# A change to a kernel

A Trainium2 kernel in raw Bass. Each change is traced through the code before it is run; then its result is given, and at the end why.

## The inputs

The reference program's inputs, by name, type and shape:

~~~text
x: float32 [8, 112, 256]
ctx_768: float32 [8, 375, 192]
g_xattn: float32 [1]
g_ffn: float32 [1]
L0_xattn_Wq: float32 [256, 256]
L0_xattn_bq: float32 [256]
L0_xattn_Wk: float32 [192, 256]
L0_xattn_bk: float32 [256]
L0_xattn_Wv: float32 [192, 256]
L0_xattn_bv: float32 [256]
L0_xattn_Wo: float32 [256, 256]
L0_xattn_bo: float32 [256]
L0_ffn_wg: float32 [256, 8]
L0_ffn_W: float32 [8, 256, 256]
L0_ffn_b: float32 [8, 256]
~~~

## The kernel

This version passes the check below. Parts that the changes do not touch are left out, as marked.

~~~python
from contextlib import ExitStack
import numpy as np
import concourse.bass as bass
from concourse import mybir
F32 = mybir.dt.float32
BF16 = mybir.dt.bfloat16
I32 = mybir.dt.int32
ALU = mybir.AluOpType
ACT = mybir.ActivationFunctionType
AX = mybir.AxisListType
B, NQ, D = 8, 112, 256
NK, DC = 375, 192
H, HD = 16, 16
E, CAP = 8, 112
SLOTS = E * CAP
EPS = 1e-5
SCALE = HD ** -0.5
REST = DC - 128
CHUNKS = [(0, 128), (128, 128), (256, NK - 256)]
NCH = len(CHUNKS)
G = H // 4
UNITS = G * NCH
K_PART = (0, 0, 0, 1, 1, 2)
Q_PART = (0, 1, 2, 0, 1, 0)
STEP = 8
MAXROW = len(K_PART)
TWO_ONES = float(np.array([0x3F803F80], np.uint32).view(np.float32)[0])
FAR = 4096
KR = 3
VR = 2
TURN = 12
S_AT = 0
HEADS = ((0,), (1,), (2,), (3, 4), (5, 6), (7, 8), (9,), (10,), (11,), (12,), (13,), (14, 15))
K_AT, K_STEPS = -12, 3
KE_AT = (-10, -9)
KSPLIT_AT = (-9, -8)
LAY_AT = -7
V_AT, V_STEPS = 6, 5
VE_AT = (10, 11)
V_LATE = 6
SPLITMAX_AT, MAXT_AT, MROW_AT = 12, 13, 14
T_AT, PV_AT = 17, 18
XBO_AT = 22
NORM_AT, WO_AT, ADD_AT = (30, 31, 32), 33, 34
LN_AT, X2T_AT, LG_AT = 36, 39, 40
END = TURN * (B - 1) + PV_AT + UNITS
QG = ((0, 1), (1, 3), (3, 6), (6, 8))
GATHERED = 6
ROUTE0_AT, PLACE0_AT, ASSIGN0_AT = 101, 102, 102
SCAT_AT = (102, 103, 104, 108, 109, 110)
LN6_AT = 107
ROW = 2 * D + 2
X1, GATE, TOKEN = D, 2 * D, 2 * D + 1
def at(s, offset, length=TURN):
    b, n = divmod(s - offset, TURN)
    return (b, n) if 0 <= b < B and n < length else None
def v_at(s, offset, length):
    found = at(s, offset, length)
    if found and found[0] == B - 1:
        found = None
    late = at(s, offset + V_LATE, length)
    return late if late and late[0] == B - 1 else found
def v_block(c, h):
    return (8 + h, 32 + h, h if h < 8 else 16 + h)[c]
def build(nc, x, ctx, gx, gf, wq, wk, wv, bqkv, wo, bo, wg, wT, be, out):
    slots = nc.dram_tensor("slots", (SLOTS, ROW), F32).ap()
    out_rows = out.rearrange("b n d -> (b n) d")
    out_v = out.rearrange("b n d -> n b d")
    with ExitStack() as stack:
        def sb(name, shape, dt=F32):
            return stack.enter_context(nc.sbuf_tensor(name, shape, dt))
        def sem(name):
            return stack.enter_context(nc.semaphore(name))
        wq_sb = sb("wq_sb", [128, 2, D])
        wk_sb = sb("wk_sb", [128, 2, D])
        wv_sb = sb("wv_sb", [128, 2, D])
# ... lines 77 to 86 left out
        before = sb("before", [NQ, NQ], BF16)
# ... lines 88 to 92 left out
        ctx_sb = sb("ctx_sb", [128, B, 2, NK])
# ... lines 94 to 104 left out
        half = sb("half", [NQ, B])
# ... lines 106 to 114 left out
        v_sb = sb("v_sb", [128, VR, NCH * H, 32])
# ... lines 116 to 118 left out
        mrows = sb("mrows", [3 * H, NQ], BF16)
# ... lines 120 to 149 left out
        sc = [stack.enter_context(nc.psum_tensor(f"sc{i}", [128, 512], F32)) for i in range(2)]
        stp = [stack.enter_context(nc.psum_tensor(f"stp{i}", [128, 512], F32)) for i in range(2)]
        pj = [stack.enter_context(nc.psum_tensor(f"pj{i}", [128, 512], F32)) for i in range(2)]
        pv = stack.enter_context(nc.psum_tensor("pv", [128, 512], F32))
        misc = stack.enter_context(nc.psum_tensor("misc", [128, 512], F32))
# ... lines 155 to 160 left out
        s_wv = sem("wv_loaded")
        s_wo = sem("wo_loaded")
        s_wg = sem("wg_loaded")
        s_wT = sem("experts_loaded")
        s_be = sem("expert_biases_loaded")
        s_be8 = sem("expert_bias_rows_loaded")
        s_ctx = [sem(f"ctx_{n}_loaded") for n in ("0", "1", "2", "3", "4_to_7")]
        s_tanh = sem("tanh_ready")
        s_bvw = sem("bv_widened")
        s_bvo = sem("bv_through_wo_in_psum")
        s_bvt = sem("bv_through_wo_taken")
        s_tbo = sem("bo_times_tanh_ready")
        s_xbo = sem("bo_added_to_x")
# ... lines 174 to 178 left out
        s_vones = sem("v_ones_ready")
# ... lines 180 to 183 left out
        s_xn = sem("xn_ready")
# ... lines 185 to 194 left out
        s_kf = sem("k_copied")
# ... lines 196 to 200 left out
        s_ve = sem("v_ready")
# ... lines 202 to 205 left out
        s_mrows = sem("max_rows_ready")
        s_mrow = sem("max_rows_laid")
# ... lines 208 to 251 left out
            def __init__(self, eng, s):
                self.eng, self.s, self.n = eng, s, 0
            def __call__(self, ins):
                self.n += 1
                ins.then_inc(self.s, 1)
                self.eng.wait_ge(self.s, self.n)
        def group_of(b):
            return [g for g, (lo, hi) in enumerate(QG) if lo <= b < hi][0]
        def q_heads(b):
            lo, hi = QG[group_of(b)]
            return q6[:, H * lo * NQ:H * hi * NQ].rearrange("p (h n) -> p h n", h=H)\
                [:, :, (b - lo) * NQ:(b - lo + 1) * NQ]
        def q_half(g, m):
            lo, hi = QG[g]
            return slice((2 * lo + m * (hi - lo)) * NQ, (2 * lo + (m + 1) * (hi - lo)) * NQ)
        def ctx_of(b):
            return min(b, 4)
        block = stack.enter_context(nc.Block())
        @block.sync
        def _(sp):
            def load_ctx(n, lo, hi):
                sp.dma_start(ctx_sb[:, lo:hi, :, :], ctx[:, lo:hi, :, :]).then_inc(s_ctx[n], 16)
            def lay_q(g, parts=(0, 1, 2)):
                lo, hi = QG[g]
                sp.wait_ge(s_qzero[g], 1)
                for part, ready in ((0, s_qhi), (1, s_qmid), (2, s_qlo)):
                    if part in parts:
                        sp.wait_ge(ready, 2 * (g + 1))
                        for j in range(len(Q_PART)):
                            if Q_PART[j] == part:
                                sp.dma_start(q6[j:128:STEP, H * lo * NQ:H * hi * NQ],
                                             parts_q[:, part, 2 * lo * NQ:2 * hi * NQ]).then_inc(s_qlaid[g], 16)
            def lay_k(b):
                if b >= KR:
                    sp.wait_ge(s_st, UNITS * (b - KR + 1))
                else:
                    sp.wait_ge(s_kones[b], 1)
                for part, ready in ((0, s_khi), (1, s_kmid), (2, s_klo)):
                    sp.wait_ge(ready, 2 * (b + 1))
                    for j in range(len(K_PART)):
                        if K_PART[j] == part:
                            sp.dma_start(k6_flat[j:128:STEP, b % KR, 0:H * NK],
                                         parts_k[:, b % 2, part, :, :].rearrange("p m n -> p (m n)"))\
                              .then_inc(s_klaid[b % 2], 16)
            def load_expert(e):
                sp.dma_start(wT_sb[:, e, :, :], wT[:, e, :, :]).then_inc(s_wT, 16)
            load_ctx(0, 0, 1)
            sp.wait_ge(s_x[0], 16)
            sp.dma_start(x_sb[:, 1:3, :], x[:, 1:3, :]).then_inc(s_x[1], 16)
            load_ctx(1, 1, 2)
            sp.dma_start(x_sb[:, 3:B, :], x[:, 3:B, :]).then_inc(s_x[2], 16)
            lay_k(0)
            lay_q(0, parts=(2,))
            lay_k(1)
            load_ctx(2, 2, 3)
            lay_q(1)
            for s in range(END):
                if found := at(s, MROW_AT, 1):
                    b, _ = found
                    sp.wait_ge(s_mrows, b + 1)
                    sp.dma_start(q_heads(b)[MAXROW:MAXROW + 3 * STEP:STEP, :, :], mrows[:, :])\
                      .then_inc(s_mrow, 16)
                if s == MROW_AT:
                    load_ctx(3, 3, 4)
                    sp.dma_start(wo_sb[:, :, :], wo).then_inc(s_wo, 16)
                    sp.dma_start(bo_sb[:, :], bo.partition_broadcast(NQ)).then_inc(s_bo, 16)
                    sp.dma_start(wg_sb[:, :, :], wg).then_inc(s_wg, 16)
                    lay_q(2)
                    load_ctx(4, 4, 8)
                if (found := at(s, LAY_AT, 1)) and found[0] > 1:
                    lay_k(found[0])
                if s == 18:
                    lay_q(3)
                if s == 30:
                    sp.wait_ge(s_empty, 1)
                    for e in range(E):
                        sp.dma_start(slots[e * CAP:(e + 1) * CAP, :], empty[:, :]).then_inc(s_cleared, 16)
                if s in (32, 44, 56, 68):
                    for e in range((s - 32) // 6, (s - 32) // 6 + 2):
                        load_expert(e)
                if s == 90:
                    sp.wait_ge(s_st, UNITS * 6)
                    sp.dma_start(be_sb, be.partition_broadcast(CAP)).then_inc(s_be, 16)
                    sp.dma_start(be8[:, :], be).then_inc(s_be8, 16)
                if s == 96:
                    sp.wait_ge(s_x1, GATHERED)
                    sp.dma_start(out_v[:, 0:GATHERED, :], rows[:, 0:GATHERED, X1:X1 + D]).then_inc(s_outx, 16)
            sp.wait_ge(s_scat, 16 * GATHERED)
            for e in range(E):
                sp.dma_start(xin[:, e, :], slots[e * CAP:(e + 1) * CAP, :]).then_inc(s_xin[e], 16)
            for t in range(2):
                sp.wait_ge(s_densed, 4 * (t + 1))
                sp.dma_start(out[GATHERED + t, :, :], last[:, t, :]).then_inc(s_outl, 16)
        @block.tensor
        def _(pe):
            def turn_xn(g):
                lo, hi = QG[g]
                if g < len(QG) - 1:
                    pe.wait_ge(s_xn, hi)
                else:
                    pe.wait_ge(s_xn3, hi - lo)
                for c, bank in ((0, misc), (1, pv)):
                    for b in range(lo, hi):
                        mm = pe.transpose(bank[:, (b - lo) * NQ:(b - lo + 1) * NQ],
                                          xn[:, b, c * 128:(c + 1) * 128], ident[0:NQ, 0:NQ])
                    mm.then_inc(s_xnT, 1)
            def project_q(g, m):
                lo, hi = QG[g]
                if m == 0:
                    pe.wait_ge(s_xnTe, 2 * (g + 1))
                if g > 0:
                    pe.wait_ge(s_qrest, 2 * g)
                for c in range(2):
                    mm = pe.matmul(stp[m][:, 0:(hi - lo) * NQ], wq_sb[:, c, m * 128:(m + 1) * 128],
                                   xnT[:, c, lo * NQ:hi * NQ], start=(c == 0), stop=(c == 1))
                mm.then_inc(s_q, 1)
            def project_k(b, n):
                if n == 0:
                    pe.wait_ge(s_ctx[ctx_of(b)], 16)
                if n < 2:
                    if b == 1:
                        pe.wait_ge(s_krest, n + 1)
                    if b >= 2:
                        pe.wait_ge(s_ve, 2 * (b - 2) + n + 1)
                    pe.matmul(pj[n][:, 0:NK], wk_sb[:, 0, n * 128:(n + 1) * 128],
                              ctx_sb[:, b, 0, :], start=True, stop=False)
                else:
                    for m in range(2):
                        rows_in = slice(m * REST, (m + 1) * REST)
                        pe.matmul(pj[m][:, 0:NK], wk_sb[rows_in, 1, m * 128:(m + 1) * 128],
                                  ctx_sb[rows_in, b, 1, :], start=False, stop=True,
                                  tile_position=(m * REST, 0)).then_inc(s_k, 1)
            def project_v(b, n):
                def keys(c, rows_in, part):
                    k0, kn = CHUNKS[c]
                    return ctx_sb[rows_in, b, part, k0:k0 + kn]
                half = D // 2
                kn = CHUNKS[2][1]
                if n < 2:
                    newest = min(b + 1, B - 1)
                    pe.wait_ge(s_kf, 2 * (newest - 1) + n + 1)
                    pe.matmul(pj[n][:, half:half + D], keys(n, slice(0, 128), 0), wv_sb[:, 0, :],
                              start=True, stop=False)
                if n == 2:
                    for c in range(2):
                        rows_in = slice(c * REST, (c + 1) * REST)
                        pe.matmul(pj[c][:, half:half + D], keys(c, rows_in, 1), wv_sb[rows_in, 1, :],
                                  start=False, stop=True, tile_position=(c * REST, 0))
                if n == 3:
                    for c in range(2):
                        pe.matmul(pj[c][0:kn, 0:half], keys(2, slice(0, 128), 0),
                                  wv_sb[:, 0, c * half:(c + 1) * half], start=True, stop=False)
                if n == 4:
                    for c in range(2):
                        rows_in = slice(c * REST, (c + 1) * REST)
                        pe.matmul(pj[c][0:kn, 0:half], keys(2, rows_in, 1),
                                  wv_sb[rows_in, 1, c * half:(c + 1) * half], start=False, stop=True,
                                  tile_position=(c * REST, 0)).then_inc(s_v, 1)
            def scores(b, h):
                if h == 0:
                    pe.wait_ge(s_klaid[b % 2], 16 * len(K_PART) * (b // 2 + 1))
                    for g, (lo, _) in enumerate(QG):
                        if b == lo:
                            pe.wait_ge(s_qlaid[g], 16 * len(Q_PART))
                if H * b + h >= 2:
                    pe.wait_ge(s_max, H * b + h - 1)
                pe.matmul(sc[h % 2][0:NQ, 0:NK], q_heads(b)[:, h, :], k6_flat[:, b % KR, h * NK:(h + 1) * NK],
                          start=True, stop=True).then_inc(s_sc, 1)
            def scores_T(b, n):
                g, c = divmod(n, NCH)
                if n == 0:
                    pe.wait_ge(s_mrow, 16 * (b + 1))
                if b == 0 and n == 0:
                    pe.wait_ge(s_qrest, 2 * len(QG))
                for j in range(4):
                    h = 4 * g + j
                    k0 = h * NK + CHUNKS[c][0]
                    mm = pe.matmul(stp[n % 2][:, j * NQ:(j + 1) * NQ],
                                   k6_flat[:, b % KR, k0:k0 + 128], q_heads(b)[:, h, :],
                                   start=True, stop=True)
                mm.then_inc(s_st, 1)
            def probs_v(b, n):
                g, c = divmod(n, NCH)
                kn = CHUNKS[c][1]
                if n == 0:
                    pe.wait_ge(s_ve, 2 * b + 2)
                if n == 0 and b > 0:
                    pe.wait_ge(s_pvt, b)
                if n == 0 and b == 0:
                    pe.wait_ge(s_vones, 1)
                pe.wait_ge(s_p, UNITS * b + n + 1)
                for j in range(4):
# ... lines 444 to 449 left out
            def turn_bv():
                pe.wait_ge(s_wo, 16)
                pe.wait_ge(s_bvw, 1)
                pe.wait_ge(s_mrows, 1)
                for g in range(2):
                    mm = pe.matmul(misc[0:NQ, 0:D], bv_wide[:, g, :], wo_sb[:, g, :],
                                   start=(g == 0), stop=(g == 1))
                mm.then_inc(s_bvo, 1)
# ... lines 458 to 524 left out
            def turn_share(t):
                pe.wait_ge(s_share, t + 1)
                pe.transpose((stp, sc)[t][0][0:E, 0:NQ], share[:, t, :], ident[0:NQ, 0:NQ])\
                  .then_inc(s_shareT, 1)
# ... lines 529 to 560 left out
            pe.wait_ge(s_wq, 16)
            for m in range(2):
                project_q(0, m)
            for n in range(K_STEPS):
                project_k(1, n)
            turn_xn(1)
            for m in range(2):
                project_q(1, m)
            for s in range(END):
                if (found := at(s, T_AT)):
                    scores_T(*found)
                if (found := at(s, S_AT)):
                    for h in HEADS[found[1]][:1]:
                        scores(found[0], h)
                if (found := at(s, K_AT, K_STEPS)) and found[0] > 1:
                    project_k(*found)
                if (found := v_at(s, V_AT, V_STEPS)):
                    if found == (0, 0):
                        pe.wait_ge(s_wv, 16)
                    project_v(*found)
                if s in (1, 12):
                    turn_xn(2 if s == 1 else 3)
                if s in (4, 5):
                    project_q(2, s - 4)
                if s in (14, 15):
                    project_q(3, s - 14)
                if (found := at(s, S_AT)):
                    for h in HEADS[found[1]][1:]:
                        scores(found[0], h)
                if found := at(s, WO_AT, 1):
                    through_wo(found[0])
                if found := at(s, MAXT_AT, 1):
# ... lines 593 to 632 left out
        def _(act):
            act.dma_start(x_sb[:, 0, :], x[:, 0, :]).then_inc(s_x[0], 16)
            act.dma_start(bqkv_sb[:, :], bqkv).then_inc(s_bias, 16)
            act.dma_start(wk_sb[:, :, :], wk).then_inc(s_wk, 16)
            act.dma_start(wq_sb[:, :, :], wq).then_inc(s_wq, 16)
            def leave(dst, src, signal):
                nc.scalar.activation(dst, src, ACT.Copy).then_inc(signal, 1)
            def k_hi(b, m):
                act.wait_ge(s_k, 2 * b + m + 1)
                if b >= 2 and m == 0:
                    act.wait_ge(s_klaid[b % 2], 16 * len(K_PART) * (b // 2))
                nc.scalar.activation(parts_k[:, b % 2, 0, m, :], pj[m][:, 0:NK], ACT.Identity,
                                     bias=bk_sb[:, m:m + 1]).then_inc(s_khi, 1)
            def k_copy(b, m):
                if b >= 3:
                    act.wait_ge(s_klo, 2 * (b - 2) + m + 1)
                nc.scalar.activation(kf[:, b % 2, m, :], pj[m][:, 0:NK], ACT.Identity,
                                     bias=bk_sb[:, m:m + 1]).then_inc(s_kf, 1)
            def k_mid(b, m):
                act.wait_ge(s_krest, 2 * b + m + 1)
                leave(parts_k[:, b % 2, 1, m, :], kf[:, b % 2, m, :], s_kmid)
            def leave_xnT(g):
                lo, hi = QG[g]
                for c, bank in ((0, misc), (1, pv)):
                    act.wait_ge(s_xnT, 2 * g + c + 1)
                    leave(xnT[:, c, lo * NQ:hi * NQ], bank[:, 0:(hi - lo) * NQ], s_xnTe)
            def q_hi(g, m):
                lo, hi = QG[g]
                act.wait_ge(s_q, 2 * g + m + 1)
                nc.scalar.activation(parts_q[:, 0, q_half(g, m)], stp[m][:, 0:(hi - lo) * NQ],
                                     ACT.Identity, bias=bq_sb[:, m:m + 1]).then_inc(s_qhi, 1)
            def q_mid(g, m):
                act.wait_ge(s_qrest, 2 * g + m + 1)
                leave(parts_q[:, 1, q_half(g, m)], rest_q[:, q_half(g, m)], s_qmid)
            def leave_v(b, c):
                act.wait_ge(s_v, 2 * b + 2)
                leave(v_sb[:, b % VR, 24 * c:24 * c + 24, 0:HD],
                      pj[c][:, 0:24 * HD].rearrange("p (k d) -> p k d", d=HD), s_ve)
            def leave_x2T(b):
                act.wait_ge(s_x2T, b + 1)
                leave(x2T[:, b % 2, :, :].rearrange("p c n -> p (c n)"), misc[:, 0:2 * NQ], s_x2Te)
            def leave_logits(b):
                act.wait_ge(s_lg, b + 1)
                leave(lg[:, b, :], misc[0:NQ, 256:256 + E], s_lge)
            def router_exp(n, lo, hi):
                act.wait_ge(s_shift, n + 1)
                nc.scalar.activation(expd[:, lo:hi, :], shifted[:, lo:hi, :], ACT.Exp)\
                    .then_inc(s_exp, 1)
            act.wait_ge(s_qzero[0], 1)
            nc.scalar.activation(table[:, :], q6[:, 0:1], ACT.Tanh).then_inc(s_table, 1)
            zero_q = q6[:, :].bitcast(F32)
            def zeros_in_q(g):
                for b in range(*QG[g]):
                    ins = nc.scalar.activation(zero_q[:, H * b * NQ // 2:H * (b + 1) * NQ // 2],
                                               zero_q[:, 0:H * NQ // 2], ACT.Copy)
                ins.then_inc(s_qzero[g], 1)
            zeros_in_q(1)
            act.dma_start(wv_sb[:, :, :], wv).then_inc(s_wv, 16)
            for n, g in enumerate((gx, gf)):
                act.dma_start(gate_sb[:, n:n + 1], g.partition_broadcast(NQ)).then_inc(s_gate, 16)
            zeros_in_q(2)
            leave_xnT(0)
            act.wait_ge(s_bias, 16)
            for m in range(2):
                k_hi(0, m)
            for m in range(2):
                k_mid(0, m)
            def lay_first_q(part):
                for j in range(len(Q_PART)):
                    if Q_PART[j] == part:
                        act.dma_start(q6[j:128:STEP, 0:H * NQ], parts_q[:, part, 0:2 * NQ])\
                           .then_inc(s_qlaid[0], 16)
            for m in range(2):
                q_hi(0, m)
            act.wait_ge(s_qzero[0], 1)
            act.wait_ge(s_qhi, 2)
            lay_first_q(0)
            for m in range(2):
                q_mid(0, m)
            act.wait_ge(s_qmid, 2)
            lay_first_q(1)
            for m in range(2):
                k_hi(1, m)
                k_copy(1, m)
            leave_xnT(1)
            for m in range(2):
                q_hi(1, m)
            for m in range(2):
                q_mid(1, m)
            act.wait_ge(s_gate, 32)
            nc.scalar.activation(tanh_sb[:, :], gate_sb[:, :], ACT.Tanh).then_inc(s_tanh, 1)
            for s in range(END):
                if found := at(s, T_AT):
                    b, n = found
                    kn = CHUNKS[n % NCH][1]
                    act.wait_ge(s_st, UNITS * b + n + 1)
                    nc.scalar.activation(prob[0:kn, n % 3, :], stp[n % 2][0:kn, 0:4 * NQ],
                                         ACT.Exp, scale=SCALE).then_inc(s_p, 1)
                for m in range(2):
                    if (found := at(s, KE_AT[m], 1)) and found[0] > 1:
                        k_hi(found[0], m)
                        k_copy(found[0], m)
                for c in range(2):
                    if found := v_at(s, VE_AT[c], 1):
                        leave_v(found[0], c)
                if s in (1, 12):
                    leave_xnT(2 if s == 1 else 3)
                if s in (5, 15):
                    for m in range(2):
                        q_hi(2 if s == 5 else 3, m)
                if s in (6, 16):
                    for m in range(2):
                        q_mid(2 if s == 6 else 3, m)
                if found := at(s, MAXT_AT, 1):
                    b, _ = found
                    act.wait_ge(s_mT, b + 1)
                    if b > 0:
                        act.wait_ge(s_mrow, 16 * b)
                    leave(mrows[:, :], misc[0:3 * H, 0:NQ], s_mrows)
                if found := at(s, X2T_AT, 1):
                    leave_x2T(found[0])
                if found := at(s, LG_AT, 1):
                    leave_logits(found[0])
                if s == ROUTE0_AT:
                    router_exp(0, 0, GATHERED)
            def leave_shareT(t):
                act.wait_ge(s_shareT, t + 1)
                leave(shareT[:, t, :], (stp, sc)[t][0][0:E, 0:NQ], s_shareTe)
            def leave_xinT(e):
                act.wait_ge(s_xinT, e + 1)
                leave(xinT[:, e, :, :].rearrange("p c n -> p (c n)"), stp[e % 2][:, 0:2 * CAP], s_xinTe)
            router_exp(1, GATHERED, GATHERED + 1)
# ... lines 765 to 774 left out
        def _(dve):
            link = Chain(dve, s_chain)
            def statistics(lo, hi):
                for b in range(lo, hi):
                    link(nc.vector.bn_stats(st1[:, b, :], x_sb[:, b, :]))
                for b in range(lo, hi):
                    ins = nc.vector.bn_aggr(mv1[:, b, :], st1[:, b, :])
                ins.then_inc(s_stat, 1)
            def normalise(lo, hi):
                dve.wait_ge(s_rstd, group_of(lo) + 1)
                for b in range(lo, hi):
                    nc.vector.tensor_scalar(xn[:, b, :], x_sb[:, b, :], mv1[:, b, 0:1], rs1[:, b:b + 1],
                                            ALU.subtract, ALU.mult).then_inc(s_xn, 1)
            def k_rest(b, m):
                dve.wait_ge(s_khi, 2 * b + m + 1)
                nc.vector.scalar_tensor_tensor(kf[:, b % 2, m, :], pj[m][:, 0:NK], bk_sb[:, m:m + 1],
                                               parts_k[:, b % 2, 0, m, :], ALU.add, ALU.subtract)\
                    .then_inc(s_krest, 1)
            def k_lo(b, m):
                dve.wait_ge(s_kmid, 2 * b + m + 1)
                nc.vector.tensor_tensor(parts_k[:, b % 2, 2, m, :], kf[:, b % 2, m, :],
                                        parts_k[:, b % 2, 1, m, :], ALU.subtract).then_inc(s_klo, 1)
            def q_rest(g, m):
                lo, hi = QG[g]
                dve.wait_ge(s_qhi, 2 * g + m + 1)
                nc.vector.scalar_tensor_tensor(rest_q[:, q_half(g, m)], stp[m][:, 0:(hi - lo) * NQ],
                                               bq_sb[:, m:m + 1], parts_q[:, 0, q_half(g, m)],
                                               ALU.add, ALU.subtract).then_inc(s_qrest, 1)
            def take_max(b, h):
                dve.wait_ge(s_sc, H * b + h + 1)
                if b >= 2 and h == 0:
                    dve.wait_ge(s_mp, b - 1)
                nc.vector.tensor_reduce(nmax[:, b % 2, h:h + 1], sc[h % 2][0:NQ, 0:NK], axis=AX.X,
                                        op=ALU.max, negate=True).then_inc(s_max, 1)
            turned = pvT[:, :].rearrange("p (k i) -> p k i", i=32)
            def turn_pv(b):
                dve.wait_ge(s_pv, b + 1)
                nc.vector.transpose(pvT[:, :], pv[:, 0:G * NQ]).then_inc(s_pvt, 1)
                dve.wait_ge(s_pvt, b + 1)
                link(nc.vector.reciprocal(rden[:, :], turned[:, :, HD]))
# ... lines 815 to 820 left out
            def turn_back(b):
                if b > 0:
                    dve.wait_ge(s_op, b)
                nc.vector.transpose(onorm[:, :, :].rearrange("p g n -> p (g n)"), onT[:, :])\
                    .then_inc(s_on, 1)
# ... lines 826 to 834 left out
            def normalise_2(b):
                dve.wait_ge(s_rstd2, b + 1)
                nc.vector.tensor_scalar(rows[:, b, 0:D], rows[:, b, X1:X1 + D], mv2[:, b, 0:1],
                                        rs2[:, b:b + 1], ALU.subtract, ALU.mult).then_inc(s_xn2, 1)
# ... lines 839 to 889 left out
            def take_bias(t):
                dve.wait_ge(s_beT, t + 1)
                nc.vector.tensor_tensor(last[:, t, :], (stp, sc)[t][1][0:NQ, 0:D],
                                        rows[:, GATHERED + t, X1:X1 + D], ALU.add).then_inc(s_beTe, 1)
                dve.wait_ge(s_beTe, t + 1)
# ... lines 895 to 911 left out
            nc.vector.tensor_copy(ident_b[:, :], ident[0:NQ, 0:NQ]).then_inc(s_identb, 1)
            dve.wait_ge(s_x[0], 16)
            statistics(0, 1)
            normalise(0, 1)
            dve.wait_ge(s_x[1], 16)
            statistics(1, 3)
            normalise(1, 3)
            dve.wait_ge(s_bias, 16)
            for m in range(2):
                k_rest(0, m)
            for m in range(2):
                k_lo(0, m)
            for m in range(2):
                q_rest(0, m)
            dve.wait_ge(s_x[2], 16)
            statistics(3, 6)
            statistics(6, 8)
            normalise(3, 6)
            for m in range(2):
                q_rest(1, m)
            for s in range(END):
                if found := at(s, NORM_AT[0], 1):
                    turn_pv(found[0])
                if found := at(s, NORM_AT[1], 1):
                    divide(found[0])
                if found := at(s, NORM_AT[2], 1):
                    turn_back(found[0])
                if found := at(s, ADD_AT, 1):
                    add_x(found[0])
                if s == LN6_AT:
                    normalise_2(GATHERED)
                if found := at(s, S_AT):
                    for h in HEADS[found[1]]:
                        take_max(found[0], h)
                if s in (5, 15):
                    for m in range(2):
                        q_rest(2 if s == 5 else 3, m)
                if s == 14:
                    nc.vector.tensor_copy(bv_wide[:, :, :], bv_sb.unsqueeze(2).to_broadcast([128, 2, NQ]))\
                        .then_inc(s_bvw, 1)
                if s == 20:
                    dve.wait_ge(s_tanh, 1)
                    dve.wait_ge(s_bo, 16)
# ... lines 955 to 998 left out
        def _(pool):
            link = Chain(pool, s_pchain)
            def rstd(g):
                lo, hi = QG[g]
                pool.wait_ge(s_stat, g + 1)
                link(nc.gpsimd.tensor_scalar(ve1[:, lo:hi], mv1[:, lo:hi, 1], EPS, None, ALU.add))
                nc.gpsimd.tensor_tensor(rs1[:, lo:hi], ve1[:, lo:hi], half[:, lo:hi], ALU.pow)\
                    .then_inc(s_rstd, 1)
            def normalise(lo, hi):
                pool.wait_ge(s_rstd, group_of(lo) + 1)
                for b in range(lo, hi):
                    nc.gpsimd.tensor_scalar(xn[:, b, :], x_sb[:, b, :], mv1[:, b, 0:1], rs1[:, b:b + 1],
                                            ALU.subtract, ALU.mult).then_inc(s_xn3, 1)
            def rstd_2(b):
                pool.wait_ge(s_stat2, b + 1)
                link(nc.gpsimd.tensor_scalar(ve2[:, b:b + 1], mv2[:, b:b + 1, 1], EPS, None, ALU.add))
                nc.gpsimd.tensor_tensor(rs2[:, b:b + 1], ve2[:, b:b + 1], half[:, b:b + 1], ALU.pow)\
                    .then_inc(s_rstd2, 1)
            def normalise_2(b):
                pool.wait_ge(s_rstd2, b + 1)
                nc.gpsimd.tensor_scalar(rows[:, b, 0:D], rows[:, b, X1:X1 + D], mv2[:, b, 0:1],
                                        rs2[:, b:b + 1], ALU.subtract, ALU.mult).then_inc(s_xn2, 1)
            def k_lo(b, m):
                pool.wait_ge(s_kmid, 2 * b + m + 1)
                nc.gpsimd.tensor_tensor(parts_k[:, b % 2, 2, m, :], kf[:, b % 2, m, :],
                                        parts_k[:, b % 2, 1, m, :], ALU.subtract).then_inc(s_klo, 1)
            def k_split(b, m):
                pool.wait_ge(s_kf, 2 * (b - 1) + m + 1)
                pool.wait_ge(s_khi, 2 * b + m + 1)
                nc.gpsimd.tensor_tensor(kf[:, b % 2, m, :], kf[:, b % 2, m, :],
                                        parts_k[:, b % 2, 0, m, :], ALU.subtract).then_inc(s_krest, 1)
                pool.wait_ge(s_krest, 2 * b + m + 1)
                nc.gpsimd.tensor_copy(parts_k[:, b % 2, 1, m, :], kf[:, b % 2, m, :]).then_inc(s_kmid, 1)
                k_lo(b, m)
            def q_lo(g, m):
                pool.wait_ge(s_qmid, 2 * g + m + 1)
                nc.gpsimd.tensor_tensor(parts_q[:, 2, q_half(g, m)], rest_q[:, q_half(g, m)],
                                        parts_q[:, 1, q_half(g, m)], ALU.subtract).then_inc(s_qlo, 1)
            def split_max(b):
                top = nmax[:, b % 2, :]
                pool.wait_ge(s_max, H * (b + 1))
                if b > 0:
                    pool.wait_ge(s_mT, b)
                link(nc.gpsimd.tensor_copy(mparts[:, 0, :], top))
                link(nc.gpsimd.tensor_tensor(mrest[:, :], top, mparts[:, 0, :], ALU.subtract))
# ... lines 1044 to 1046 left out
            def scatter(b):
                nc.gpsimd.indirect_dma_start(
                    slots, bass.IndirectOffsetOnAxis(ap=slot[:, b:b + 1], axis=0), rows[:, b, :],
                    None, bounds_check=SLOTS - 1, oob_is_err=False).then_inc(s_scat, 16)
            link(nc.gpsimd.memset(ident[:, :], 0.0))
            nc.gpsimd.affine_select(out=ident[:, :], in_=ident[:, :], compare_op=ALU.not_equal,
# ... lines 1053 to 1056 left out
            def ones_in_k(r):
                for lo, hi in ((0, 1000), (1000, 2000), (2000, 3008)):
                    ins = nc.gpsimd.memset(k6_flat[:, r, :].bitcast(F32)[:, lo:hi], TWO_ONES)
                ins.then_inc(s_kones[r], 1)
            def zeros_in_q(g):
                for b in range(*QG[g]):
                    ins = nc.gpsimd.memset(zero_q[:, H * b * NQ // 2:H * (b + 1) * NQ // 2], 0.0)
                ins.then_inc(s_qzero[g], 1)
            ones_in_k(0)
            rstd(0)
            pool.wait_ge(s_xn, 1)
            ones_in_k(2)
            rstd(1)
            pool.wait_ge(s_xn, 3)
            zeros_in_q(3)
            for m in range(2):
                q_lo(0, m)
            rstd(2)
            rstd(3)
            pool.wait_ge(s_xn, 6)
            for m in range(2):
                k_split(1, m)
            for m in range(2):
                q_lo(1, m)
            normalise(6, 8)
            nc.gpsimd.memset(v_sb[:, :, :, HD:32], 1.0).then_inc(s_vones, 1)
            def more_constants():
                link(nc.gpsimd.memset(empty[:, :], 0.0))
                nc.gpsimd.iota(empty[:, TOKEN:TOKEN + 1].bitcast(I32), pattern=[[0, 1]], base=FAR,
                               channel_multiplier=0).then_inc(s_empty, 1)
                nc.gpsimd.iota(rows[:, :, TOKEN].bitcast(I32), pattern=[[NQ, B]], base=0,
                               channel_multiplier=1).then_inc(s_token, 1)
                nc.gpsimd.memset(every[:, :], 1.0).then_inc(s_tri, 1)
                link(nc.gpsimd.memset(before[:, :], 1.0))
                nc.gpsimd.affine_select(out=before[:, :], in_=before[:, :], compare_op=ALU.is_gt,
                                        fill=0.0, base=0, pattern=[[1, NQ]],
                                        channel_multiplier=-1).then_inc(s_tri, 1)
                nc.gpsimd.iota(expert_no[:, :, :], pattern=[[0, B], [1, E]], base=0,
                               channel_multiplier=0, allow_small_or_imprecise_dtypes=True)\
                    .then_inc(s_eno, 1)
            for s in range(END):
                if found := at(s, SPLITMAX_AT, 1):
                    split_max(found[0])
                if (found := at(s, LN_AT, 1)) and found[0] < GATHERED:
                    rstd_2(found[0])
                    normalise_2(found[0])
                if s == LN6_AT:
                    rstd_2(GATHERED)
                for m in range(2):
                    if (found := at(s, KSPLIT_AT[m], 1)) and found[0] > 1:
                        k_split(found[0], m)
                if s in (6, 16):
                    for m in range(2):
                        q_lo(2 if s == 6 else 3, m)
                if s == 18:
                    more_constants()
                if found := at(s, XBO_AT, 1):
                    b, _ = found
                    pool.wait_ge(s_tbo, 1)
                    nc.gpsimd.tensor_tensor(x_sb[:, b, :], x_sb[:, b, :], bo_sb[:, :], ALU.add)\
                      .then_inc(s_xbo, 1)
                if s in SCAT_AT:
                    if s == SCAT_AT[0]:
                        pool.wait_ge(s_cleared, 16 * E)
                        pool.wait_ge(s_slot, 1)
                    scatter(SCAT_AT.index(s))
            rstd_2(B - 1)
            pool.wait_ge(s_outx, 16)
            for e in range(E):
                pool.wait_ge(s_res, e + 1)
                nc.gpsimd.indirect_dma_start(
                    out_rows, bass.IndirectOffsetOnAxis(
                        ap=xin[:, e, TOKEN:TOKEN + 1].bitcast(I32), axis=0), res[:, e, :],
                    None, bounds_check=B * NQ - 1, oob_is_err=False).then_inc(s_out, 16)
            pool.wait_ge(s_out, 16 * E)
            pool.wait_ge(s_outl, 32)
def kernel(x, ctx_768, g_xattn, g_ffn, L0_xattn_Wq, L0_xattn_bq, L0_xattn_Wk, L0_xattn_bk,
           L0_xattn_Wv, L0_xattn_bv, L0_xattn_Wo, L0_xattn_bo, L0_ffn_wg, L0_ffn_W, L0_ffn_b):
# ... lines 1135 to 1137 left out
    def by_dim(w):
        w = np.asarray(w)
        lead = w.shape[:-1]
        return w.reshape(*lead, H // 2, 2, HD).transpose(*range(len(lead)), -2, -1, -3).reshape(*lead, D)
    def two_parts(w):
        w = np.asarray(w)
        return np.stack([w[0:128], np.concatenate([w[128:DC], w[128:DC]])], axis=1)
# ... lines 1145 to 1163 left out
    args = [nc.dram_tensor(n, a.shape, mybir.dt.from_np(a.dtype), kind="ExternalInput").ap()
            for n, a in arrays.items()]
    args.append(nc.dram_tensor("out", (B, NQ, D), F32, kind="ExternalOutput").ap())
# ... lines 1167 to 1169 left out
~~~

## The check

Each version is built for the chip and then run in the instruction-level simulator with its race detector on. The run must end, and the outputs must be finite and agree with the reference within bounds. A version can fail by a data race, a semaphore race, a deadlock, NaN or inf, wrong values, a read of memory that it has not written, or a refusal by the build. The simulator fills memory that was never written with NaN and refuses most reads of bytes that still belong to an earlier tile.

## Change 1, to the kernel above

~~~diff
--- before.py
+++ after.py
@@ -30,10 +30,10 @@
 VR = 2
 TURN = 12
 S_AT = 0
-HEADS = ((0,), (1,), (2,), (3, 4), (5, 6), (7, 8), (9,), (10,), (11,), (12,), (13,), (14, 15))
+HEADS = ((0,), (1,), (2, 3), (4, 5), (6, 7), (8,), (9,), (10,), (11,), (12,), (13,), (14, 15))
 K_AT, K_STEPS = -12, 3
-KE_AT = (-10, -9)
-KSPLIT_AT = (-9, -8)
+KE_AT = (-10, -8)
+KSPLIT_AT = (-9, -7)
 LAY_AT = -7
 V_AT, V_STEPS = 6, 5
 VE_AT = (10, 11)
@@ -41,6 +41,7 @@
 SPLITMAX_AT, MAXT_AT, MROW_AT = 12, 13, 14
 T_AT, PV_AT = 17, 18
 XBO_AT = 22
+CTX_AT = -22
 NORM_AT, WO_AT, ADD_AT = (30, 31, 32), 33, 34
 LN_AT, X2T_AT, LG_AT = 36, 39, 40
 END = TURN * (B - 1) + PV_AT + UNITS
@@ -54,9 +55,14 @@
 def at(s, offset, length=TURN):
     b, n = divmod(s - offset, TURN)
     return (b, n) if 0 <= b < B and n < length else None
+def k_at(s, offset, third, length=1):
+    if 0 <= s - third < length:
+        return 2, s - third
+    found = at(s, offset, length)
+    return found if found and found[0] > 2 else None
 def v_at(s, offset, length):
     found = at(s, offset, length)
-    if found and found[0] == B - 1:
+    if found and found[0] in (0, B - 1):
         found = None
     late = at(s, offset + V_LATE, length)
     return late if late and late[0] == B - 1 else found
@@ -164,7 +170,7 @@
         s_wT = sem("experts_loaded")
         s_be = sem("expert_biases_loaded")
         s_be8 = sem("expert_bias_rows_loaded")
-        s_ctx = [sem(f"ctx_{n}_loaded") for n in ("0", "1", "2", "3", "4_to_7")]
+        s_ctx = [sem(f"ctx_{b}_loaded") for b in range(B)]
         s_tanh = sem("tanh_ready")
         s_bvw = sem("bv_widened")
         s_bvo = sem("bv_through_wo_in_psum")
@@ -264,13 +270,11 @@
         def q_half(g, m):
             lo, hi = QG[g]
             return slice((2 * lo + m * (hi - lo)) * NQ, (2 * lo + (m + 1) * (hi - lo)) * NQ)
-        def ctx_of(b):
-            return min(b, 4)
         block = stack.enter_context(nc.Block())
         @block.sync
         def _(sp):
-            def load_ctx(n, lo, hi):
-                sp.dma_start(ctx_sb[:, lo:hi, :, :], ctx[:, lo:hi, :, :]).then_inc(s_ctx[n], 16)
+            def load_ctx(b):
+                sp.dma_start(ctx_sb[:, b, :, :], ctx[:, b, :, :]).then_inc(s_ctx[b], 16)
             def lay_q(g, parts=(0, 1, 2)):
                 lo, hi = QG[g]
                 sp.wait_ge(s_qzero[g], 1)
@@ -295,32 +299,34 @@
                               .then_inc(s_klaid[b % 2], 16)
             def load_expert(e):
                 sp.dma_start(wT_sb[:, e, :, :], wT[:, e, :, :]).then_inc(s_wT, 16)
-            load_ctx(0, 0, 1)
+            load_ctx(0)
             sp.wait_ge(s_x[0], 16)
             sp.dma_start(x_sb[:, 1:3, :], x[:, 1:3, :]).then_inc(s_x[1], 16)
-            load_ctx(1, 1, 2)
+            load_ctx(1)
             sp.dma_start(x_sb[:, 3:B, :], x[:, 3:B, :]).then_inc(s_x[2], 16)
             lay_k(0)
             lay_q(0, parts=(2,))
+            load_ctx(2)
             lay_k(1)
-            load_ctx(2, 2, 3)
             lay_q(1)
             for s in range(END):
-                if found := at(s, MROW_AT, 1):
+                if (found := at(s, MROW_AT, 1)) and found[0] > 0:
                     b, _ = found
                     sp.wait_ge(s_mrows, b + 1)
                     sp.dma_start(q_heads(b)[MAXROW:MAXROW + 3 * STEP:STEP, :, :], mrows[:, :])\
                       .then_inc(s_mrow, 16)
-                if s == MROW_AT:
-                    load_ctx(3, 3, 4)
+                if s == 12:
                     sp.dma_start(wo_sb[:, :, :], wo).then_inc(s_wo, 16)
                     sp.dma_start(bo_sb[:, :], bo.partition_broadcast(NQ)).then_inc(s_bo, 16)
                     sp.dma_start(wg_sb[:, :, :], wg).then_inc(s_wg, 16)
+                if found := k_at(s, LAY_AT, 13):
+                    lay_k(found[0])
+                if s == 13:
+                    load_ctx(3)
                     lay_q(2)
-                    load_ctx(4, 4, 8)
-                if (found := at(s, LAY_AT, 1)) and found[0] > 1:
-                    lay_k(found[0])
-                if s == 18:
+                if (found := at(s, CTX_AT, 1)) and found[0] > 3:
+                    load_ctx(found[0])
+                if s == 30:
                     lay_q(3)
                 if s == 30:
                     sp.wait_ge(s_empty, 1)
@@ -367,11 +373,13 @@
                 mm.then_inc(s_q, 1)
             def project_k(b, n):
                 if n == 0:
-                    pe.wait_ge(s_ctx[ctx_of(b)], 16)
+                    pe.wait_ge(s_ctx[b], 16)
                 if n < 2:
                     if b == 1:
                         pe.wait_ge(s_krest, n + 1)
-                    if b >= 2:
+                    if b == 2:
+                        pe.wait_ge(s_kf, n + 1)
+                    if b > 2:
                         pe.wait_ge(s_ve, 2 * (b - 2) + n + 1)
                     pe.matmul(pj[n][:, 0:NK], wk_sb[:, 0, n * 128:(n + 1) * 128],
                               ctx_sb[:, b, 0, :], start=True, stop=False)
@@ -385,26 +393,28 @@
                 def keys(c, rows_in, part):
                     k0, kn = CHUNKS[c]
                     return ctx_sb[rows_in, b, part, k0:k0 + kn]
+                bank = sc if b == 0 else pj
                 half = D // 2
                 kn = CHUNKS[2][1]
-                if n < 2:
+                if n < 2 and b > 0:
                     newest = min(b + 1, B - 1)
                     pe.wait_ge(s_kf, 2 * (newest - 1) + n + 1)
-                    pe.matmul(pj[n][:, half:half + D], keys(n, slice(0, 128), 0), wv_sb[:, 0, :],
+                if n < 2:
+                    pe.matmul(bank[n][:, half:half + D], keys(n, slice(0, 128), 0), wv_sb[:, 0, :],
                               start=True, stop=False)
                 if n == 2:
                     for c in range(2):
                         rows_in = slice(c * REST, (c + 1) * REST)
-                        pe.matmul(pj[c][:, half:half + D], keys(c, rows_in, 1), wv_sb[rows_in, 1, :],
+                        pe.matmul(bank[c][:, half:half + D], keys(c, rows_in, 1), wv_sb[rows_in, 1, :],
                                   start=False, stop=True, tile_position=(c * REST, 0))
                 if n == 3:
                     for c in range(2):
-                        pe.matmul(pj[c][0:kn, 0:half], keys(2, slice(0, 128), 0),
+                        pe.matmul(bank[c][0:kn, 0:half], keys(2, slice(0, 128), 0),
                                   wv_sb[:, 0, c * half:(c + 1) * half], start=True, stop=False)
                 if n == 4:
                     for c in range(2):
                         rows_in = slice(c * REST, (c + 1) * REST)
-                        pe.matmul(pj[c][0:kn, 0:half], keys(2, rows_in, 1),
+                        pe.matmul(bank[c][0:kn, 0:half], keys(2, rows_in, 1),
                                   wv_sb[rows_in, 1, c * half:(c + 1) * half], start=False, stop=True,
                                   tile_position=(c * REST, 0)).then_inc(s_v, 1)
             def scores(b, h):
@@ -413,7 +423,9 @@
                     for g, (lo, _) in enumerate(QG):
                         if b == lo:
                             pe.wait_ge(s_qlaid[g], 16 * len(Q_PART))
-                if H * b + h >= 2:
+                if H * b + h < 2:
+                    pe.wait_ge(s_ve, h + 1)
+                else:
                     pe.wait_ge(s_max, H * b + h - 1)
                 pe.matmul(sc[h % 2][0:NQ, 0:NK], q_heads(b)[:, h, :], k6_flat[:, b % KR, h * NK:(h + 1) * NK],
                           start=True, stop=True).then_inc(s_sc, 1)
@@ -564,26 +576,27 @@
             for n in range(K_STEPS):
                 project_k(1, n)
             turn_xn(1)
-            for m in range(2):
-                project_q(1, m)
+            pe.wait_ge(s_wv, 16)
+            for n in range(V_STEPS):
+                project_v(0, n)
             for s in range(END):
                 if (found := at(s, T_AT)):
                     scores_T(*found)
                 if (found := at(s, S_AT)):
                     for h in HEADS[found[1]][:1]:
                         scores(found[0], h)
-                if (found := at(s, K_AT, K_STEPS)) and found[0] > 1:
+                if found := k_at(s, K_AT, 6, K_STEPS):
                     project_k(*found)
-                if (found := v_at(s, V_AT, V_STEPS)):
-                    if found == (0, 0):
-                        pe.wait_ge(s_wv, 16)
+                if found := v_at(s, V_AT, V_STEPS):
                     project_v(*found)
-                if s in (1, 12):
-                    turn_xn(2 if s == 1 else 3)
+                if s in (0, 1):
+                    project_q(1, s)
+                if s in (2, 10):
+                    turn_xn(2 if s == 2 else 3)
                 if s in (4, 5):
                     project_q(2, s - 4)
-                if s in (14, 15):
-                    project_q(3, s - 14)
+                if s in (12, 13):
+                    project_q(3, s - 12)
                 if (found := at(s, S_AT)):
                     for h in HEADS[found[1]][1:]:
                         scores(found[0], h)
@@ -666,8 +679,15 @@
                 leave(parts_q[:, 1, q_half(g, m)], rest_q[:, q_half(g, m)], s_qmid)
             def leave_v(b, c):
                 act.wait_ge(s_v, 2 * b + 2)
-                leave(v_sb[:, b % VR, 24 * c:24 * c + 24, 0:HD],
-                      pj[c][:, 0:24 * HD].rearrange("p (k d) -> p k d", d=HD), s_ve)
+                if b == 0:
+                    kn = CHUNKS[2][1]
+                    nc.scalar.activation(v_sb[0:kn, 0, 24 * c:24 * c + 8, 0:HD],
+                                         sc[c][0:kn, 0:8 * HD].rearrange("p (k d) -> p k d", d=HD), ACT.Copy)
+                    leave(v_sb[:, 0, 24 * c + 8:24 * c + 24, 0:HD],
+                          sc[c][:, 8 * HD:24 * HD].rearrange("p (k d) -> p k d", d=HD), s_ve)
+                else:
+                    leave(v_sb[:, b % VR, 24 * c:24 * c + 24, 0:HD],
+                          pj[c][:, 0:24 * HD].rearrange("p (k d) -> p k d", d=HD), s_ve)
             def leave_x2T(b):
                 act.wait_ge(s_x2T, b + 1)
                 leave(x2T[:, b % 2, :, :].rearrange("p c n -> p (c n)"), misc[:, 0:2 * NQ], s_x2Te)
@@ -693,17 +713,17 @@
             zeros_in_q(2)
             leave_xnT(0)
             act.wait_ge(s_bias, 16)
-            for m in range(2):
-                k_hi(0, m)
-            for m in range(2):
-                k_mid(0, m)
             def lay_first_q(part):
                 for j in range(len(Q_PART)):
                     if Q_PART[j] == part:
                         act.dma_start(q6[j:128:STEP, 0:H * NQ], parts_q[:, part, 0:2 * NQ])\
                            .then_inc(s_qlaid[0], 16)
             for m in range(2):
+                k_hi(0, m)
+            for m in range(2):
                 q_hi(0, m)
+            for m in range(2):
+                k_mid(0, m)
             act.wait_ge(s_qzero[0], 1)
             act.wait_ge(s_qhi, 2)
             lay_first_q(0)
@@ -711,14 +731,13 @@
                 q_mid(0, m)
             act.wait_ge(s_qmid, 2)
             lay_first_q(1)
-            for m in range(2):
-                k_hi(1, m)
-                k_copy(1, m)
             leave_xnT(1)
-            for m in range(2):
-                q_hi(1, m)
-            for m in range(2):
-                q_mid(1, m)
+            k_hi(1, 0)
+            k_copy(1, 0)
+            for c in range(2):
+                leave_v(0, c)
+            k_hi(1, 1)
+            k_copy(1, 1)
             act.wait_ge(s_gate, 32)
             nc.scalar.activation(tanh_sb[:, :], gate_sb[:, :], ACT.Tanh).then_inc(s_tanh, 1)
             for s in range(END):
@@ -729,26 +748,30 @@
                     nc.scalar.activation(prob[0:kn, n % 3, :], stp[n % 2][0:kn, 0:4 * NQ],
                                          ACT.Exp, scale=SCALE).then_inc(s_p, 1)
                 for m in range(2):
-                    if (found := at(s, KE_AT[m], 1)) and found[0] > 1:
+                    if found := k_at(s, KE_AT[m], 8 + m):
                         k_hi(found[0], m)
                         k_copy(found[0], m)
                 for c in range(2):
                     if found := v_at(s, VE_AT[c], 1):
                         leave_v(found[0], c)
-                if s in (1, 12):
-                    leave_xnT(2 if s == 1 else 3)
-                if s in (5, 15):
+                if s in (1, 5, 13):
                     for m in range(2):
-                        q_hi(2 if s == 5 else 3, m)
-                if s in (6, 16):
+                        q_hi((1, 5, 13).index(s) + 1, m)
+                if s in (2, 10):
+                    leave_xnT(2 if s == 2 else 3)
+                if s in (3, 6, 14):
                     for m in range(2):
-                        q_mid(2 if s == 6 else 3, m)
+                        q_mid((3, 6, 14).index(s) + 1, m)
                 if found := at(s, MAXT_AT, 1):
                     b, _ = found
                     act.wait_ge(s_mT, b + 1)
                     if b > 0:
                         act.wait_ge(s_mrow, 16 * b)
                     leave(mrows[:, :], misc[0:3 * H, 0:NQ], s_mrows)
+                    if b == 0:
+                        act.wait_ge(s_mrows, 1)
+                        act.dma_start(q_heads(0)[MAXROW:MAXROW + 3 * STEP:STEP, :, :], mrows[:, :])\
+                           .then_inc(s_mrow, 16)
                 if found := at(s, X2T_AT, 1):
                     leave_x2T(found[0])
                 if found := at(s, LG_AT, 1):
@@ -915,20 +938,18 @@
             normalise(0, 1)
             dve.wait_ge(s_x[1], 16)
             statistics(1, 3)
-            normalise(1, 3)
             dve.wait_ge(s_bias, 16)
             for m in range(2):
                 k_rest(0, m)
             for m in range(2):
+                q_rest(0, m)
+            for m in range(2):
                 k_lo(0, m)
-            for m in range(2):
-                q_rest(0, m)
+            normalise(1, 3)
             dve.wait_ge(s_x[2], 16)
             statistics(3, 6)
             statistics(6, 8)
             normalise(3, 6)
-            for m in range(2):
-                q_rest(1, m)
             for s in range(END):
                 if found := at(s, NORM_AT[0], 1):
                     turn_pv(found[0])
@@ -943,9 +964,9 @@
                 if found := at(s, S_AT):
                     for h in HEADS[found[1]]:
                         take_max(found[0], h)
-                if s in (5, 15):
+                if s in (2, 6, 14):
                     for m in range(2):
-                        q_rest(2 if s == 5 else 3, m)
+                        q_rest((2, 6, 14).index(s) + 1, m)
                 if s == 14:
                     nc.vector.tensor_copy(bv_wide[:, :, :], bv_sb.unsqueeze(2).to_broadcast([128, 2, NQ]))\
                         .then_inc(s_bvw, 1)
@@ -1067,8 +1088,8 @@
             pool.wait_ge(s_xn, 1)
             ones_in_k(2)
             rstd(1)
-            pool.wait_ge(s_xn, 3)
             zeros_in_q(3)
+            nc.gpsimd.memset(v_sb[:, :, :, HD:32], 1.0).then_inc(s_vones, 1)
             for m in range(2):
                 q_lo(0, m)
             rstd(2)
@@ -1076,10 +1097,6 @@
             pool.wait_ge(s_xn, 6)
             for m in range(2):
                 k_split(1, m)
-            for m in range(2):
-                q_lo(1, m)
-            normalise(6, 8)
-            nc.gpsimd.memset(v_sb[:, :, :, HD:32], 1.0).then_inc(s_vones, 1)
             def more_constants():
                 link(nc.gpsimd.memset(empty[:, :], 0.0))
                 nc.gpsimd.iota(empty[:, TOKEN:TOKEN + 1].bitcast(I32), pattern=[[0, 1]], base=FAR,
@@ -1103,11 +1120,13 @@
                 if s == LN6_AT:
                     rstd_2(GATHERED)
                 for m in range(2):
-                    if (found := at(s, KSPLIT_AT[m], 1)) and found[0] > 1:
+                    if found := k_at(s, KSPLIT_AT[m], 12 + m):
                         k_split(found[0], m)
-                if s in (6, 16):
+                if s in (3, 6, 15):
                     for m in range(2):
-                        q_lo(2 if s == 6 else 3, m)
+                        q_lo((3, 6, 15).index(s) + 1, m)
+                if s == 4:
+                    normalise(6, 8)
                 if s == 18:
                     more_constants()
                 if found := at(s, XBO_AT, 1):
~~~

### Trace

1. Hunks in order.
- HEADS regrouped, KE_AT and KSPLIT_AT widened, CTX_AT added.
- `k_at` added; `v_at` drops b = 0.
- `s_ctx` becomes eight semaphores; `load_ctx(b)` moves one batch.
- SP: `load_ctx(2)` before `lay_k(1)`; the b = 0 max-row DMA leaves SP; wo, bo and wg at 12; `lay_k(2)`, `load_ctx(3)`, `lay_q(2)` at 13; `lay_q(3)` at 30.
- `project_k(2)` waits on `s_kf`; `project_v(0)` uses `sc`; `scores(0,0/1)` wait on `s_ve`.
- PE: `project_v(0)` before the loop; q and xn work at steps 0, 1, 2, 4, 5, 10, 12, 13.
- ACT: `leave_v(0)` from `sc` in two pieces each, prologue reordered, `mrows` DMA for b = 0.
- DVE: `q_rest(0)` before `k_lo(0)`, `normalise(1,3)` later, `q_rest(1)` at step 2.
- Pool: `wait_ge(s_xn, 3)` removed, ones in V earlier, `q_lo(1)` at 3, `normalise(6,8)` at 4, `k_split(2)` at 12 and 13.

2. Heads: (0)(1)(2,3)(4,5)(6,7)(8)...(13)(14,15) has 12 entries and 16 heads in ascending order. PE and DVE walk the same table, so `s_sc` and `s_max` counts agree.

3. `k_at`: `project_k(2,n)` runs at s = 6, 7, 8; `k_hi/k_copy(2,m)` at 8, 9; `k_split(2,m)` at 12, 13; `lay_k(2)` at 13. Batch 3 resumes at 24..26, 26 and 28, 27 and 29, and 29. Batch 7 has K at 72..74, copies at 74 and 76, laying at 77. No batch is doubled or skipped.

4. Context: batches 0 to 2 load before the loop, 3 at s = 13, 4 at 26, 5 at 38, 6 at 50, 7 at 62. `project_k(3)` is at 24 and `project_k(4)` at 36, each under `pe.wait_ge(s_ctx[b], 16)`. `project_v(b)` follows `project_k(b)` on PE. `ctx_sb` has one slot per batch, so nothing is overwritten.

5. Does `project_k(2,n)` overwrite pj[n] too soon? The new wait is `s_kf >= n+1`, met by `k_copy(1,n)`, the last reader on ACT; `k_hi(1,n)` precedes it. DVE's `k_rest(0,n)` finished before `project_k(1,n)` by its `s_krest` wait. V(0) no longer enters pj. Closed.

6. `kf[0]` and `parts_k[0]` are rewritten by batch 2 at steps 8 and 9, and `k_copy(2)` has no `s_klo` wait. `k_hi(2,0)` waits `s_klaid[0] >= 96`; all six `lay_k(0)` DMAs count there, the last issued after `s_klo >= 2`. The earlier reads, including `k_lo(0)`, are therefore done.

7. Next V in pj: `project_v(1,n)` at 18 waits `s_kf >= 3+n`, which is `k_copy(2,n)`. `project_k(3,n)` waits `s_ve >= 3+n`, which is `leave_v(1,n)`. Counts agree with `leave_v(0)` as 1 and 2.

8. V(0) in `sc`: groups write columns 128:384 on 128 partitions, then columns 0:128 on 119. The first group has stopped before the second `start=True`; the Trainium skill's PSUM page says starting clears flags over the whole bank, not data, so the finished columns survive. The two row tiles use different banks.

9. Would `leave_v(0)` read unwritten PSUM? It reads [0:119, 0:128] and [:, 128:384], exactly what was written. That leaves rows 119..127 of the chunk-2 V blocks unwritten. Lines of `probs_v` are left out, but its `kn` is printed, and `prob[0:kn, n % 3, :]` puts chunk 2 always in slot 2, whose rows 119..127 are never written. A reader of 128 rows would already have failed the kernel before the change, so the contraction stops at `kn`. Block indices 24c..24c+7 and 24c+8..24c+23 match `v_block`.

10. The first activation of each pair has no increment. Its follower on ACT does, and the Trainium skill's PSUM page calls the ScalarE queue strict FIFO. `scores(0,0)` waits `s_ve >= 1`, `scores(0,1)` waits 2, so each `sc` bank has been read before its score matmul writes it.

11. V slot 0 is rewritten by `leave_v(2)` at 34. It waits `s_v >= 6`; `project_v(2)` follows every `probs_v(0)` on PE. The ones memset touches only columns 16:32, and PE waits `s_vones`.

12. Semaphores fed by two engines. `s_klo`: DVE gives 1 and 2, Pool gives 3 and 4. Could Pool's come first, now that `k_lo(0)` is later? Pool still waits `s_xn >= 6`, and `normalise(3,6)` remains behind `k_lo(0)` on DVE. `s_kmid`: ACT's `k_mid(0)` precedes `k_copy(1,0)`, on which `k_split(1,0)` waits. `s_krest`: `project_k(1)` waits for 1 and 2 before batch 1 exists. None of these three mixes.

13. Removed Pool wait `s_xn >= 3`: the next work zeroes q6 for batches 6 and 7, which `lay_q(3)` gates on `s_qzero[3]`. The following memset and `q_lo(0)` need no xn.

14. misc and pv: `turn_xn(2)` at 2 follows `project_q(1,0)` at 0, which waits `s_xnTe >= 4`. `turn_xn(3)` at 10 follows `project_q(2,0)`, waiting 6. `turn_max(0)` at 13 follows `project_q(3,0)` at 12, waiting 8. stp: groups 1, 2, 3 wait `s_qrest` 2, 4, 6; `scores_T(0,0)` waits 8. `normalise(6,8)` at Pool step 4 feeds `s_xn3` before PE step 10.

15. Max rows: ACT writes `mrows`, waits `s_mrows >= 1`, then issues the DMA. Do scores still read q6? `s_mT` follows `split_max(0)`, which waits `s_max >= 16`, so all batch-0 scores are over. Partitions 6, 14, 22 are not the laid q rows, and ACT had waited `s_qzero[0]`. The next write of `mrows` waits `s_mrow >= 16`; SP's batch-1 DMA waits `s_mrows >= 2`, so increments stay ordered.

16. Deadlock, prologue: ACT `k_hi(0)`, `q_hi(0)`; DVE `k_rest(0)`, `q_rest(0)`; ACT `k_mid(0)`, `q_mid(0)`; DVE `k_lo(0)`, `normalise(1,3)`; PE `turn_xn(1)`; ACT `leave_xnT(1)`; PE `project_v(0)`; ACT `leave_v(0)`; each waits only on something earlier. `rstd(1)` is ahead of Pool's long work, and `rstd(2)` precedes the `s_xn >= 6` wait.

17. Deadlock, loop: SP sits in `lay_q(1)` until Pool step 3; PE steps 0 to 3 need only `lay_k(0)` and `lay_q(0)`, already issued. Group 1 chain: PE 0/1, ACT 1, DVE 2, ACT 3, Pool 3. Group 3 chain: PE 12/13, ACT 13, DVE 14, ACT 14, Pool 15. `lay_k(2)` at SP 13 needs Pool 12/13, which need `scores(0,15)` at PE 11. `lay_k(3)` at 29 needs `s_st >= 12` from PE step 28. No cycle.

18. Earlier wo, bo and wg loads write their own named tensors as far as the lines show; declarations are partly left out, so aliasing is not guessed. `lay_q(3)` at 30 precedes batch 6 at 72.

19. Weighing: no fault survives. The riskiest new access is `project_v(0)` sharing `sc` with the first scores, closed by `pe.wait_ge(s_ve, h + 1)` and the partition-limited copy. The forecast is a pass, with residual doubt in the unseen prologue and `turn_bv` placement.

Verdict before the run: it passes the check (chance of passing: 88 in 100).

### Result

The version passed the check. It also gave the right result on a Trainium2 chip.

## Why change 1 passed

A near version read memory that it had not written, or went out of bounds:

~~~text
RuntimeError: Attempt to read data for psum tensor sc0 (id: 1) accessed memory that's partially uninitialized
~~~

From that version to this one:

~~~diff
--- before.py
+++ after.py
@@ -680,6 +680,13 @@
             def leave_v(b, c):
                 act.wait_ge(s_v, 2 * b + 2)
-                leave(v_sb[:, b % VR, 24 * c:24 * c + 24, 0:HD],
-                      (pj if b else sc)[c][:, 0:24 * HD].rearrange("p (k d) -> p k d", d=HD), s_ve)
+                if b == 0:
+                    kn = CHUNKS[2][1]
+                    nc.scalar.activation(v_sb[0:kn, 0, 24 * c:24 * c + 8, 0:HD],
+                                         sc[c][0:kn, 0:8 * HD].rearrange("p (k d) -> p k d", d=HD), ACT.Copy)
+                    leave(v_sb[:, 0, 24 * c + 8:24 * c + 24, 0:HD],
+                          sc[c][:, 8 * HD:24 * HD].rearrange("p (k d) -> p k d", d=HD), s_ve)
+                else:
+                    leave(v_sb[:, b % VR, 24 * c:24 * c + 24, 0:HD],
+                          pj[c][:, 0:24 * HD].rearrange("p (k d) -> p k d", d=HD), s_ve)
             def leave_x2T(b):
                 act.wait_ge(s_x2T, b + 1)
~~~

V of batch 0 moves into the `sc` banks, and that copy could most easily have broken. `project_v(0)` writes columns 128:384 on 128 partitions, but columns 0:128 only through `bank[c][0:kn, 0:half]`, with kn = 375 - 256 = 119. Partitions 119 to 127 of columns 0:128 stay unwritten.

The near version copied `(pj if b else sc)[c][:, 0:24 * HD]`, all 128 partitions of 384 columns, and the run stopped at `sc0` as "partially uninitialized". The rule that decides is the checker's: no ScalarE copy may read memory never written. The message names the tensor, not the instruction; `leave_v(0, 0)` is the likely reader, since only that copy differs.

This version reads `sc[c][0:kn, 0:8 * HD]` and `sc[c][:, 8 * HD:24 * HD]`, exactly the written parts. The other branch may keep the wide copy from `pj`, because `project_k` had already filled `pj[n][:, 0:NK]`, 375 columns on 128 partitions, so the extra nine rows hold old finite data.

The same banks then serve the scores. `pe.wait_ge(s_ve, h + 1)` holds the first score matmul in each bank until its copy is done. The increment sits on the second activation of each pair, behind the first in ScalarE's strict FIFO queue, as the Trainium skill's PSUM page states.

The trace in hindsight. The forecast was right. Step 9 decided it by matching the two reads, [0:119, 0:128] and [:, 128:384], to the writes; step 10 closed the reuse of the banks. Step 16 is false where it says "`rstd(1)` is ahead of Pool's long work": `ones_in_k(0)` and `ones_in_k(2)` come before it, each setting 3008 fp32 columns, against 1792 for `zeros_in_q(3)` and 1536 for the V memset. The order still has no cycle. Step 9's limit of `probs_v` to `kn` rows was inferred from left-out lines, and step 15's order of `s_mT` after `split_max(0)` rests on the left-out body of `turn_max`. The pass supports both, and it settles the doubt about the unseen prologue and `turn_bv` for this check. The chip result was right too.

To carry over. When a stage's output moves to another PSUM bank, compare the copy's partitions and columns with what is written in the new bank, since the old bank may have been filled by an earlier, wider matmul. Then check that the bank's next writer waits for the last part of that copy.
